# A change to a kernel

A Trainium2 kernel in raw Bass for eight cores. Each change is traced through the code before it is run; then its result is given, and at the end why.

## The inputs

From the reference program:

~~~python
kernel_name = 'mk_prb_d1_jaxref_1024_f3efc2'
def setup_inputs(seed: int = 0):
    np.random.seed(seed)
    _w = jnp.asarray
    def _L0_attn_setup():
        import jax, jax.numpy as jnp
        import numpy as np
        NUM_HEADS = 16
        DIM = 1024
        HARMONICS = 32
        B, L = (2, 2048)
        def holo_linear(x, basis, phase, amp):
            resonance = jnp.einsum('bli,hi->blh', x, basis)
            w = amp * jnp.cos(phase)
            return jnp.einsum('blh,oh->blo', resonance, w)
        key = jax.random.key(seed)
        ks = jax.random.split(key, 13)
        two_pi = 2.0 * np.pi
        def make_proj(k0, k1):
            basis = jax.random.normal(k0, (HARMONICS, DIM), dtype=jnp.float32)
            basis = basis / jnp.linalg.norm(basis, axis=1, keepdims=True)
            phase = jax.random.normal(k1, (DIM, HARMONICS), dtype=jnp.float32) * two_pi
            amp = jnp.ones((DIM, HARMONICS), dtype=jnp.float32) / HARMONICS
            return (basis, phase, amp)
        x = jax.random.normal(ks[0], (B, L, DIM), dtype=jnp.float32)
        bq, pq, aq = make_proj(ks[1], ks[2])
        bk, pk, ak = make_proj(ks[3], ks[4])
        bv, pv, av = make_proj(ks[5], ks[6])
        bo, po, ao = make_proj(ks[7], ks[8])
        return {'x': x, 'basis_q': bq, 'phase_q': pq, 'amp_q': aq, 'basis_k': bk, 'phase_k': pk, 'amp_k': ak, 'basis_v': bv, 'phase_v': pv, 'amp_v': av, 'basis_o': bo, 'phase_o': po, 'amp_o': ao}
    _L0_attn_in = _L0_attn_setup()
    def _L0_ffn_setup():
        import jax, jax.numpy as jnp
        import numpy as np
        B, S, D = (1, 2048, 1024)
        E, K, F = (8, 2, 1408)
        NS = 2
        SCALE = 2.5
        def _swiglu_mlp(x, wg, wu, wd):
            return jax.nn.silu(x @ wg) * (x @ wu) @ wd
        key = jax.random.key(seed)
        ks = jax.random.split(key, 8)
        s = 0.02
        return {'hidden_states': jax.random.normal(ks[0], (B, S, D), jnp.float32), 'gate_w': jax.random.normal(ks[1], (E, D), jnp.float32) * s, 'w_gate': jax.random.normal(ks[2], (E, D, F), jnp.float32) * s, 'w_up': jax.random.normal(ks[3], (E, D, F), jnp.float32) * s, 'w_down': jax.random.normal(ks[4], (E, F, D), jnp.float32) * s, 'sw_gate': jax.random.normal(ks[5], (D, F * NS), jnp.float32) * s, 'sw_up': jax.random.normal(ks[6], (D, F * NS), jnp.float32) * s, 'sw_down': jax.random.normal(ks[7], (F * NS, D), jnp.float32) * s}
    _L0_ffn_in = _L0_ffn_setup()
    _d = {
        "L0_attn_x": _L0_attn_in["x"],
        "L0_attn_basis_q": _L0_attn_in["basis_q"],
        "L0_attn_phase_q": _L0_attn_in["phase_q"],
        "L0_attn_amp_q": _L0_attn_in["amp_q"],
        "L0_attn_basis_k": _L0_attn_in["basis_k"],
        "L0_attn_phase_k": _L0_attn_in["phase_k"],
        "L0_attn_amp_k": _L0_attn_in["amp_k"],
        "L0_attn_basis_v": _L0_attn_in["basis_v"],
        "L0_attn_phase_v": _L0_attn_in["phase_v"],
        "L0_attn_amp_v": _L0_attn_in["amp_v"],
        "L0_attn_basis_o": _L0_attn_in["basis_o"],
        "L0_attn_phase_o": _L0_attn_in["phase_o"],
        "L0_attn_amp_o": _L0_attn_in["amp_o"],
        "L0_ffn_gate_w": _L0_ffn_in["gate_w"],
        "L0_ffn_w_gate": _L0_ffn_in["w_gate"],
        "L0_ffn_w_up": _L0_ffn_in["w_up"],
        "L0_ffn_w_down": _L0_ffn_in["w_down"],
        "L0_ffn_sw_gate": _L0_ffn_in["sw_gate"],
        "L0_ffn_sw_up": _L0_ffn_in["sw_up"],
        "L0_ffn_sw_down": _L0_ffn_in["sw_down"],
    }
    _x0 = _d["L0_attn_x"]
    _d["L0_attn_x"] = jax.random.normal(jax.random.fold_in(jax.random.key(seed), 1), (8, 2048, 1024), dtype=_x0.dtype)
    del _x0
    return _d
~~~

## The kernel

This version passes the check below. Parts that the changes do not touch are left out, as marked.

~~~python
import numpy as np
from contextlib import ExitStack
import concourse.bass as bass
import concourse.mybir as mybir
from concourse.bass_utils import run_bass_kernel_spmd
F32 = mybir.dt.float32
BF16 = mybir.dt.bfloat16
I32 = mybir.dt.int32
U32 = mybir.dt.uint32
AF = mybir.ActivationFunctionType
ALU = mybir.AluOpType
AX = mybir.AxisListType.X
T = 2048
D = 1024
NC8 = 8
NT = 16
NTG = 4
HARM = 32
E = 8
FE = 1408
NFM = 11
NFS = 22
BIG = 100.0
EPS_LN = 1e-5
TWO_PI = 6.283185307179586
HALF_PI = 1.5707963267948966
INV_2PI = 1.0 / TWO_PI
PI_LO = 3.1415925
MAIN_T = 8
OV = 4
OV_T = 4
NTILE = E * MAIN_T + OV * OV_T
NUNIT = E + OV
XN = 8
YN = 4
SKIP = 1048576.0
NSTEP = 256
NGRP = 11
PX_STEP = 24
OH_STEP = 40
def tiles_of(u):
    return MAIN_T if u < E else OV_T
def tile0(u):
    return u * MAIN_T if u < E else E * MAIN_T + (u - E) * OV_T
def blocks_of(u):
    return 2 if u < E else 1
def block0(u):
    return 2 * u if u < E else 2 * E + (u - E)
def spread(items, first, last, into):
    n = len(items)
    for k, it in enumerate(items):
        into[first + (k * (last - first)) // n].append(it)
def fill_plan():
    plan = [[] for _ in range(NSTEP + 1)]
    def gu(half):
        out = []
        for c in range(NFS):
            for tg in (2 * half, 2 * half + 1):
                out += [("G", c, tg), ("U", c, tg)]
        return out
    def down(tg):
        return [("D", tg * 4 + tt, d, part) for tt in range(4) for d in range(2)
                for part in range(3)]
    spread(gu(0), 1, 110, plan)
# ... lines 65 to 69 left out
    for qb in range(3):
        put = False
        for s in range(64 * (qb + 1) + 5, NSTEP):
            for k, it in enumerate(plan[s]):
                if not put and (it[0] != "D" or it[2] == 0 or it[3] == 0):
                    plan[s].insert(k, ("R", qb))
                    put = True
                    break
            if put:
                break
    plan[NSTEP] = down(3)
    plan[NSTEP].insert(2, ("R", 3))
    return plan
class Marks:
    def __init__(self):
        self.at = {}
    def __getitem__(self, key):
        return self.at.get(key, 1)
class Count:
    def __init__(self, marks, name):
        self.n = 0
        self.marks = marks
        self.name = name
    def up(self, *event):
        self.n += 1
        if event:
            self.marks.at[(self.name,) + event] = self.n
        return self.n
def build_once(M):
    nc = bass.Bass("TRN2", target_bir_lowering=False)
    x_h = nc.dram_tensor("x", [T, D], F32, kind="ExternalInput")
    basis = {p: nc.dram_tensor(f"basis_{p}", [HARM, D], F32, kind="ExternalInput")
             for p in "qkvo"}
    phase = {p: nc.dram_tensor(f"phase_{p}", [D, HARM], F32, kind="ExternalInput")
             for p in "qkvo"}
    amp = {p: nc.dram_tensor(f"amp_{p}", [D, HARM], F32, kind="ExternalInput")
           for p in "qkvo"}
    gate_w_h = nc.dram_tensor("gate_w", [E, D], F32, kind="ExternalInput")
    w_gate_h = nc.dram_tensor("w_gate", [E, D, FE], F32, kind="ExternalInput")
    w_up_h = nc.dram_tensor("w_up", [E, D, FE], F32, kind="ExternalInput")
    w_down_h = nc.dram_tensor("w_down", [E, FE, D], F32, kind="ExternalInput")
    sw_gate_h = nc.dram_tensor("sw_gate", [D, 2 * FE], F32, kind="ExternalInput")
    sw_up_h = nc.dram_tensor("sw_up", [D, 2 * FE], F32, kind="ExternalInput")
    sw_down_h = nc.dram_tensor("sw_down", [2 * FE, D], F32, kind="ExternalInput")
    out_h = nc.dram_tensor("out", [T, D], F32, kind="ExternalOutput")
    xn_h = nc.dram_tensor("xn", [T, D], BF16, kind="Internal")
    kept = [nc.dram_tensor(f"kept_{n}", [OV * 128, NC8 * FE], BF16, kind="Internal") for n in "gud"]
    base = (nc.sbuf_base + 31) // 32 * 32
    def at(name, shape, dtype, offset):
        return nc.alloc_sbuf_tensor_at(name, shape, dtype, offset=base + offset)
    K0 = 204800
    ident_bf = at("ident_bf", [128, 128], BF16, K0)
    ident_f = at("ident_f", [128, 128], F32, K0 + 256)
    wTo = at("wTo", [128, D], BF16, K0 + 768)
    Cpad = at("Cpad", [128, 4 * 128], BF16, K0 + 2816)
    rv = at("rv", [128, NT * HARM], BF16, K0 + 3840)
    ones32 = at("ones32", [128, 32], BF16, K0 + 4864)
    bias = at("bias", [128, 1], F32, K0 + 4928)
    lg_all = at("lg_all", [128, 128], F32, K0 + 4960)
    zeros = at("zeros", [128, 352], BF16, K0 + 7072)
    idxG = at("idxG", [128, NTILE], I32, K0 + 5472)
    wsl = at("wsl", [128, NTILE], F32, K0 + 6112)
    idxWG = at("idxWG", [128, OV], I32, K0 + 6432)
    idxO = at("idxO", [128, E], I32, K0 + 6464)
    nblk = at("nblk", [128, 2 * E + OV], I32, K0 + 6656)
    ntil = at("ntil", [128, NTILE], I32, K0 + 6752)
    xnT = at("xnT", [128, NC8 * T], BF16, 0)
    gring = [at(f"gring{b}", [128, 2 * NC8 * 256], BF16, 32768 + 8192 * b) for b in range(3)]
    rk4 = at("rk4", [128, T], BF16, 57344)
    rq = at("rq", [HARM, T], BF16, 65536)
    U = at("U", [128, 4 * 512], BF16, 61440)
    A = [at(f"A{qb}", [128, 4 * 512], BF16, 69632 + 4096 * qb) for qb in range(NTG)]
# ... lines 142 to 183 left out
    R_ = {n: at("r_" + n, [128, 128], F32, Q0 + 512 * k) for k, n in enumerate(r_names)}
    Q1 = Q0 + 512 * len(r_names)
    c16 = ("m1", "m2", "z", "a", "rw", "w1", "w2", "r1", "r2", "b1", "b2", "t1", "t2", "s1", "s2",
           "wb1", "wb2", "wc1", "wc2")
    C16 = {n: at("c_" + n, [128, 16], F32, Q1 + 64 * k) for k, n in enumerate(c16)}
    Q2 = Q1 + 64 * len(c16)
    i16 = [at(f"i16_{k}", [128, 16], I32, Q2 + 64 * k) for k in range(2)]
# ... lines 191 to 193 left out
    e8 = ("n", "ov", "vo", "bo", "t", "e8")
    E8 = {n: at("e_" + n, [128, 8], F32, Q4 + 32 * k) for k, n in enumerate(e8)}
    Q5 = Q4 + 32 * len(e8)
    v32 = ("ind", "t", "u", "vi")
    V32 = {n: at("v_" + n, [128, OV * E], F32, Q5 + 128 * k) for k, n in enumerate(v32)}
    Q6 = Q5 + 128 * len(v32)
    v4 = ("any", "ev", "mv", "t")
    V4 = {n: at("v4_" + n, [128, OV], F32, Q6 + 32 * k) for k, n in enumerate(v4)}
    Q7 = Q6 + 32 * len(v4)
    iotaP = at("iotaP", [128, 1], F32, Q7)
    lop1 = at("lop1", [128, 1], F32, Q7 + 32)
    nf = at("nf", [128, 2 * E + OV], F32, Q7 + 448)
    tf = at("tf", [128, NTILE], F32, Q7 + 544)
    tq = at("tq", [128, NTILE], F32, Q7 + 864)
    tq2 = at("tq2", [128, NTILE], F32, Q7 + 1184)
    iotaT = at("iotaT", [128, NTILE], F32, Q7 + 1504)
    Q8 = Q7 + 1824
    mb = at("mb", [128, 128], BF16, Q8)
    low = at("low", [128, 128], BF16, Q8 + 256)
    ones128 = at("ones128", [128, 128], BF16, Q8 + 512)
    OHb = [at(f"OHb{k}", [128, 128], BF16, Q8 + 768 + 256 * k) for k in range(4)]
    V = [at(f"V{k}", [128, 5 * NTILE], BF16, Q8 + 1792 + 800 * k) for k in range(4)]
    accT = at("accT", [128, 5 * NTILE], F32, Q8 + 4992)
    wG = [at(f"wG{b}", [128, NC8 * FE], BF16, 81920 * b) for b in range(2)]
    wU = [at(f"wU{b}", [128, NC8 * FE], BF16, 81920 * b + 22528) for b in range(2)]
    y = at("y", [128, YN * D], F32, 45056)
    sg = [at(f"sg{b}", [128, 512], BF16, 61440 + 1024 * b) for b in range(2)]
    xg = at("xg", [128, XN * D], BF16, 65536)
    wD = at("wD", [128, NFM * D], BF16, 126976)
    xT = [at(f"xT{b}", [128, NC8 * 1024], BF16, 149504 + 16384 * b) for b in range(2)]
    hT = at("hT", [128, NFM * 1024], BF16, 182272)
    def xTu(u):
        return xT[u % 2]
    s0 = ExitStack()
    q_hi = [s0.enter_context(nc.psum_tensor(f"q_hi{b}", [128, 1024], BF16)) for b in range(2)]
    q_lo = s0.enter_context(nc.psum_tensor("q_lo", [128, 1024], BF16))
    q_lg = s0.enter_context(nc.psum_tensor("q_lg", [128, 512], F32))
    q_rq = s0.enter_context(nc.psum_tensor("q_rq", [128, 512], F32))
    q_rk = s0.enter_context(nc.psum_tensor("q_rk", [128, 512], F32))
    q_A = [s0.enter_context(nc.psum_tensor(f"q_A{b}", [128, 512], F32)) for b in range(2)]
    s0.close()
    s1 = ExitStack()
    p_sc = s1.enter_context(nc.psum_tensor("p_sc", [128, 2048], F32))
    p_pv = s1.enter_context(nc.psum_tensor("p_pv", [128, 512], F32))
    p_sm = s1.enter_context(nc.psum_tensor("p_sm", [128, 512], F32))
    p_f = [s1.enter_context(nc.psum_tensor(f"p_f{b}", [128, 512], F32)) for b in range(2)]
# ... lines 240 to 244 left out
    plan = fill_plan()
    flat = [(s, it) for s in range(NSTEP + 1) for it in plan[s]]
    def bank_of(it):
        return {"G": 0, "U": 1, "R": 1, "PX": 0, "OH": 1}[it[0]] if it[0] != "D" else it[2]
    before = {}
    held = [None, None]
    for s, it in flat:
        b = bank_of(it)
        before[it] = held[b]
# ... lines 254 to 256 left out
    def v3(t_):
        return t_.ap().rearrange("p (i e) -> p i e", e=8)
    def b3(t_):
        return bass.AP(t_, 0, [[16, 128], [1, 16], [0, 8]])
    def e3(t_):
        return bass.AP(t_, 0, [[8, 128], [0, 16], [1, 8]])
    with ExitStack() as st_sem:
        def sem(name):
            return st_sem.enter_context(nc.semaphore(name))
        pe_done = sem("pe_done")
        vec_done = sem("vec_done")
        act_done = sem("act_done")
        pool_done = sem("pool_done")
# ... lines 270 to 276 left out
        out_sent = [sem(f"out_sent{b}") for b in range(2)]
        wgu_in = [sem(f"wgu_in{b}") for b in range(2)]
        wd_in = sem("wd_in")
        gu_kept = [sem(f"gu_kept{b}") for b in range(2)]
        d_kept = sem("d_kept")
        kept_clear = sem("kept_clear")
        xg_in = [sem(f"xg_in{b}") for b in range(XN)]
        y_in = [sem(f"y_in{b}") for b in range(YN)]
        y_sent = [sem(f"y_sent{b}") for b in range(YN)]
        def sync(e):
            for i in range(NT):
# ... lines 288 to 290 left out
                e.dma_start(x_t[i % 4][:, :], x_h[i * 128:(i + 1) * 128, :]
                            ).then_inc(x_in[i % 4], 16)
                if i >= 3:
                    j = i - 3
                    e.wait_ge(act_done, M["act", "hi", j])
                    e.dma_start(xn_h[j * 128:(j + 1) * 128, :], hi_t[j % 2][:, :]
                                ).then_inc(xn_sent[j % 2], 16)
            for j in range(NT - 3, NT):
                e.wait_ge(act_done, M["act", "hi", j])
                e.dma_start(xn_h[j * 128:(j + 1) * 128, :], hi_t[j % 2][:, :]
                            ).then_inc(xn_sent[j % 2], 16)
            e.wait_ge(vec_done, M["vec", "const"])
            for n, h in enumerate(kept):
                for q in range(OV):
                    e.wait_ge(pe_done, M["pe", "sc", 8 * (n * OV + q)])
                    e.dma_start(h[q * 128:(q + 1) * 128, :].rearrange("p (c j) -> p c j", j=352),
                                bass.AP(zeros, 0, [[352, 128], [0, NC8 * FE // 352], [1, 352]])
                                ).then_inc(kept_clear, 16)
            for i in range(2):
                e.dma_start(xo[i][:, :], x_h[i * 128:(i + 1) * 128, :]).then_inc(xo_in[i], 16)
            for i in range(NT):
                b = i % 2
                e.wait_ge(vec_done, M["vec", "evac", ("D", i, 1, 2)])
                e.dma_start(out_h[i * 128:(i + 1) * 128, :], xo[b][:, :]
                            ).then_inc(out_sent[b], 16)
                if i + 2 < NT:
                    e.wait_ge(out_sent[b], 16 * (i // 2 + 1))
                    e.dma_start(xo[b][:, :], x_h[(i + 2) * 128:(i + 3) * 128, :]
                                ).then_inc(xo_in[b], 16)
            for b in range(YN):
                e.wait_ge(y_sent[b], 16 * NTILE // YN)
        def gpsimd(g):
            C = Count(M, "pool")
            last_row = g.alloc_register("last_row")
            g.reg_mov(last_row, T - 1)
            last_kept = g.alloc_register("last_kept")
            g.reg_mov(last_kept, OV * 128 - 1)
            C.up("iota2d")
            g.iota(iota2d[:, :], [[1, 128]], channel_multiplier=-1,
                   allow_small_or_imprecise_dtypes=True).then_inc(pool_done, 1)
            for k, p in enumerate("qkvo"):
                g.dma_start(bas_bf[:, k * D:(k + 1) * D], basis[p][:, :]).then_inc(basis_in, 16)
            g.dma_start(gw_f[:, :], gate_w_h[:, :]).then_inc(basis_in, 16)
            def load_group(k):
                c0 = (k % NGRP) * 256
                b = k % 3
                for m, w in enumerate((sw_gate_h, sw_up_h)):
                    g.dma_start(gring[b][:, m * 2048:(m + 1) * 2048].rearrange(
                        "p (k f) -> p k f", k=NC8),
                        w[:, c0:c0 + 256].rearrange("(k p) f -> p k f", p=128)
                    ).then_inc(gu_in[b], 16)
# ... lines 342 to 360 left out
            for name, tile, pat, mult, first in (
# ... lines 362 to 365 left out
                    ("e8", E8["e8"][:, :], [[MAIN_T, 8]], 0, 0),
                    ("vi", V32["vi"].ap().rearrange("p (v e) -> p v e", e=8), [[1, OV], [0, 8]],
                     0, 0),
                    ("iotaT", iotaT[:, 0:E * MAIN_T].rearrange("p (e t) -> p e t", t=MAIN_T),
                     [[0, E], [128, MAIN_T]], 0, 0),
                    ("iotaT2", iotaT[:, E * MAIN_T:NTILE].rearrange("p (e t) -> p e t", t=OV_T),
                     [[0, OV], [128, OV_T]], 0, 0)):
                C.up("route_consts")
                g.iota(tile, pat, base=first, channel_multiplier=mult,
                       allow_small_or_imprecise_dtypes=True).then_inc(pool_done, 1)
            for k in range(3, 2 * NGRP):
                kk = k - 3
                half, c = kk // NGRP, (kk % NGRP) * 2 + 1
                g.wait_ge(pe_done, M["pe", "item", ("U", c, 2 * half + 1)])
                load_group(k)
                if k == 10:
                    g.wait_ge(vec_done, M["vec", "tables"])
                    g.wait_ge(pe_done, M["pe", "item", ("OH", NT - 1)])
                    for q in range(2):
                        g.dma_start(
                            Dw[:, q * 11 * D:(q + 1) * 11 * D].rearrange("p (c d) -> p c d", c=11),
                            sw_down_h[q * FE:(q + 1) * FE, :].rearrange("(c p) d -> p c d", p=128)
                        ).then_inc(dw_in, 16)
            def load_w(u, m):
                b = u % 2
                w, h = ((wG, w_gate_h), (wU, w_up_h))[m]
                if u < E:
                    g.dma_start(w[b][:, :], h[u].rearrange("(p c) f -> p (c f)", c=NC8)
                                ).then_inc(wgu_in[b], 16)
                else:
                    g.indirect_dma_start(
                        w[b][:, :], None, kept[m][:, :],
                        bass.IndirectOffsetOnAxis(ap=idxWG[:, u - E:u - E + 1].bitcast(U32), axis=0),
                        bounds_check=last_kept, oob_is_err=False).then_inc(wgu_in[b], 16)
            def load_d(u):
                if u < E:
                    g.dma_start(wD[:, :].rearrange("p (c d) -> p c d", c=NFM),
                                w_down_h[u].rearrange("(c p) d -> p c d", p=128)
                                ).then_inc(wd_in, 16)
                else:
                    g.indirect_dma_start(
                        wD[:, :], None, kept[2][:, :],
                        bass.IndirectOffsetOnAxis(ap=idxWG[:, u - E:u - E + 1].bitcast(U32),
                                                  axis=0),
                        bounds_check=last_kept, oob_is_err=False).then_inc(wd_in, 16)
            def keep(u):
                b = u % 2
                where = bass.IndirectOffsetOnAxis(ap=idxO[:, u:u + 1].bitcast(U32), axis=0)
                g.wait_ge(wgu_in[b], 32 * (u // 2 + 1))
                g.wait_ge(kept_clear, 16 * 3 * OV)
                for w, h in ((wG, kept[0]), (wU, kept[1])):
                    g.indirect_dma_start(h[:, :], where, w[b][:, :], None,
                                         bounds_check=last_kept, oob_is_err=False
                                         ).then_inc(gu_kept[b], 16)
                g.wait_ge(wd_in, 16 * (u + 1))
                g.indirect_dma_start(kept[2][:, :], where, wD[:, :], None,
                                     bounds_check=last_kept, oob_is_err=False).then_inc(d_kept, 16)
            def gathers(u):
                for t in range(tiles_of(u)):
                    a = tile0(u) + t
                    if a >= XN:
                        g.wait_ge(pe_done, M["pe", "xT", a - XN])
                    g.indirect_dma_start(
                        xg[:, (a % XN) * D:(a % XN + 1) * D], None, xn_h[:, :],
                        bass.IndirectOffsetOnAxis(ap=idxG[:, a:a + 1].bitcast(U32), axis=0),
                        bounds_check=last_row, oob_is_err=False).then_inc(xg_in[a % XN], 16)
            def rows_out(a):
                g.indirect_dma_start(
                    y[:, (a % YN) * D:(a % YN + 1) * D], None, out_h[:, :],
                    bass.IndirectOffsetOnAxis(ap=idxG[:, a:a + 1].bitcast(U32), axis=0),
                    bounds_check=last_row, oob_is_err=False).then_inc(y_in[a % YN], 16)
            g.wait_ge(pe_done, M["pe", "sc", 191])
            C.up("xg_clear")
            g.memset(xg[:, :], 0.0).then_inc(pool_done, 1)
            g.wait_ge(pool_done, M["pool", "xg_clear"])
            g.wait_ge(xn_sent[0], 16 * NT // 2)
            g.wait_ge(xn_sent[1], 16 * NT // 2)
            gathers(0)
            g.wait_ge(pe_done, M["pe", "item", ("U", NFS - 1, 3)])
            load_w(0, 0)
            load_w(0, 1)
            g.wait_ge(pe_done, M["pe", "sc", NSTEP - 1])
            C.up("y_clear")
            g.memset(y[:, :], 0.0).then_inc(pool_done, 1)
            gathers(1)
            g.wait_ge(pe_done, M["pe", "merged"])
            for u in range(NUNIT):
                if u:
                    g.wait_ge(pe_done, M["pe", "down", u - 1])
                    if u < E + 1:
                        g.wait_ge(d_kept, 16 * u)
                load_d(u)
                if u + 1 < NUNIT:
                    if u:
                        g.wait_ge(pe_done, M["pe", "gu", u - 1])
                        if u < E + 1:
                            g.wait_ge(gu_kept[(u - 1) % 2], 32 * ((u - 1) // 2 + 1))
                    if u == E - 1:
                        keep(u)
                        g.wait_ge(gu_kept[0], 32 * E // 2)
                        g.wait_ge(gu_kept[1], 32 * E // 2)
                    load_w(u + 1, 0)
                if u == 0:
                    g.wait_ge(pool_done, M["pool", "y_clear"])
                    g.wait_ge(out_sent[0], 16 * NT // 2)
                    g.wait_ge(out_sent[1], 16 * NT // 2)
                else:
                    for b in range(YN):
                        g.wait_ge(y_sent[b], 16 * tile0(u) // YN)
                for t in range(YN):
                    rows_out(tile0(u) + t)
                if u + 1 < NUNIT:
                    load_w(u + 1, 1)
                if u + 2 < NUNIT:
                    gathers(u + 2)
                if u < E - 1:
                    keep(u)
                for t in range(tiles_of(u)):
                    a = tile0(u) + t
                    g.wait_ge(vec_done, M["vec", "y", a])
                    g.indirect_dma_start(
                        out_h[:, :],
                        bass.IndirectOffsetOnAxis(ap=idxG[:, a:a + 1].bitcast(U32), axis=0),
                        y[:, (a % YN) * D:(a % YN + 1) * D], None,
                        bounds_check=last_row, oob_is_err=False).then_inc(y_sent[a % YN], 16)
                    if 2 <= t and t + 2 < tiles_of(u):
                        g.wait_ge(y_sent[(a + 2) % YN], 16 * ((a + 2) // YN))
                        rows_out(a + 2)
        def vector(v):
            C = Count(M, "vec")
            def own():
                if C.n:
                    v.wait_ge(vec_done, C.n)
            v.wait_ge(pool_done, M["pool", "iota2d"])
            C.up()
            v.tensor_single_scalar(ident_bf[:], iota2d[:], 0.0, ALU.is_equal).then_inc(vec_done, 1)
            C.up()
            v.tensor_single_scalar(ident_f[:], iota2d[:], 0.0, ALU.is_equal).then_inc(vec_done, 1)
            C.up()
            v.memset(onesrow[:], 1.0).then_inc(vec_done, 1)
# ... lines 506 to 509 left out
            C.up()
            v.memset(zeros[:], 0.0).then_inc(vec_done, 1)
            C.up()
            v.memset(epsln[:], EPS_LN).then_inc(vec_done, 1)
# ... lines 514 to 529 left out
            v.tensor_copy(bask4.ap().rearrange("p (c r h) -> p c r h", c=NC8, r=4),
                          bass.AP(q_hi[0], 256, [[1024, 128], [32, 8], [0, 4], [1, 32]])
                          ).then_inc(vec_done, 1)
            C.up()
# ... lines 534 to 556 left out
            def norms(i):
                b = i % 2
                v.wait_ge(act_done, M["act", "sqrt", i])
                if i >= 2:
                    v.wait_ge(act_done, M["act", "hi", i - 2])
                    v.wait_ge(pool_done, M["pool", "xf", i - 2])
                C.up()
                v.reciprocal(rs_t[b][:, :], sd_t[b][:, :]).then_inc(vec_done, 1)
                own()
                C.up("stat", i)
                v.scalar_tensor_tensor(nm_t[b][:, :], mv_t[b][:, 0:1], -1.0, rs_t[b][:, :],
                                       ALU.mult, ALU.mult).then_inc(vec_done, 1)
# ... lines 569 to 689 left out
            def routing():
# ... lines 691 to 711 left out
                for m, mk in (("m1", mk1), ("m2", mk2)):
# ... lines 713 to 723 left out
                    C.up()
                    v.tensor_reduce(c["a"][:], v3(eq), AX, ALU.min).then_inc(vec_done, 1)
                    yield
                    own()
# ... lines 728 to 760 left out
                for k, (m, w) in enumerate((("m1", "w1"), ("m2", "w2"))):
# ... lines 762 to 779 left out
                    C.up()
                    v.tensor_copy(c["wc1" if k == 0 else "wc2"][:], c["t1"][:]).then_inc(vec_done, 1)
                    C.up()
                    v.tensor_copy(c["wb1" if k == 0 else "wb2"][:], wbf[3 * k + 1][:]
# ... lines 784 to 787 left out
                yield PX_STEP
                v.wait_ge(pe_done, M["pe", "item", ("PX",)])
                own()
                C.up()
# ... lines 792 to 884 left out
                for i in range(NT):
                    if i:
                        v.wait_ge(pe_done, M["pe", "item", ("OH", i - 1)])
                        own()
                        C.up("evac", ("OH", i - 1))
# ... lines 890 to 894 left out
                    for k in range(2):
                        b_, s_, w_ = ("b1", "s1", "w1") if k == 0 else ("b2", "s2", "w2")
                        o = (2 * i + k) % 4
                        if i >= 2:
                            v.wait_ge(pe_done, M["pe", "item", ("OH", i - 2)])
                        if k == 0:
                            own()
# ... lines 902 to 912 left out
                    yield OH_STEP + 3 * i
                v.wait_ge(pe_done, M["pe", "item", ("OH", NT - 1)])
                own()
                C.up("evac", ("OH", NT - 1))
                v.tensor_tensor(accT[:], accT[:], p_f[1][:, 0:400], ALU.add).then_inc(vec_done, 1)
                yield
                N = NTILE
# ... lines 920 to 961 left out
                def over_v(t_):
                    return bass.AP(t_, 0, [[8, 128], [0, OV], [1, 8]])
# ... lines 964 to 1048 left out
            def evac(it):
                if it[0] in ("PX", "OH"):
                    return
                v.wait_ge(pe_done, M["pe", "item", it])
                if it[0] == "G":
                    _, c, tg = it
# ... lines 1055 to 1059 left out
                elif it[0] == "U":
# ... lines 1061 to 1067 left out
                    if c == 0 and tg >= 2:
                        v.wait_ge(pe_done, M["pe", "item", ("D", (tg - 2) * 4 + 3, 1, 2)])
                    C.up("evac", it)
                    v.scalar_tensor_tensor(hS[tg % 2][:, c * 512:(c + 1) * 512], silu_t[:], 0.5,
# ... lines 1072 to 1084 left out
            def head_group(q):
                gq = q % 4
                v.wait_ge(pe_done, M["pe", "pv", q * 16 + 15])
                if gq == 0 and q:
                    v.wait_ge(pe_done, M["pe", "item", ("R", q // 4 - 1)])
                own()
                C.up()
# ... lines 1092 to 1095 left out
                for h in range(3):
                    own()
                    C.up()
                    v.reciprocal(sum_t[:, h * 176:min(h * 176 + 176, 512)],
                                 sum_t[:, h * 176:min(h * 176 + 176, 512)]).then_inc(vec_done, 1)
                    yield
                own()
# ... lines 1103 to 1120 left out
            for u in range(NUNIT):
                for cf in range(NFM):
                    for blk in range(blocks_of(u)):
# ... lines 1124 to 1126 left out
                        if k == 0:
                            v.wait_ge(pe_done, M["pe", "down", u - 1] if u else M["pe", "merged"])
                            if u == 0:
                                for b in range(2):
# ... lines 1131 to 1136 left out
                for t in range(tiles_of(u)):
                    a = tile0(u) + t
                    v.wait_ge(y_in[a % YN], 16 * (a // YN + 1))
                    for d in range(2):
                        v.wait_ge(pe_done, M["pe", "dn", a, d])
# ... lines 1142 to 1145 left out
        def scalar(s):
            C = Count(M, "act")
            def own():
                if C.n:
                    s.wait_ge(act_done, C.n)
# ... lines 1151 to 1180 left out
            def root(i):
                s.wait_ge(vec_done, M["vec", "aggr", i])
                if i >= 2:
                    s.wait_ge(vec_done, M["vec", "stat", i - 2])
                C.up("sqrt", i)
                s.activation(sd_t[i % 2][:, :], mv_t[i % 2][:, 1:2], AF.Sqrt, bias=epsln[:]
                             ).then_inc(act_done, 1)
# ... lines 1188 to 1213 left out
            for st in range(NSTEP):
                s.wait_ge(pe_done, M["pe", "sc", st])
                if st >= 2:
                    s.wait_ge(pe_done, M["pe", "pv", st - 2])
# ... lines 1218 to 1220 left out
                for it in plan[st]:
                    if it[0] == "G":
                        _, c, tg = it
                        s.wait_ge(pe_done, M["pe", "item", it])
                        if tanh_before is not None:
                            s.wait_ge(vec_done, M["vec", "evac", tanh_before])
# ... lines 1227 to 1247 left out
        def rows_T(s, C, u, t):
            a = tile0(u) + t
            s.wait_ge(pe_done, M["pe", "xT", a])
            if t == 0 and u >= 2:
                s.wait_ge(pe_done, M["pe", "gu", u - 2])
            C.up("xT", a)
            s.activation(xTu(u).ap().rearrange("p (c t) -> p c t", c=NC8)[:, :, t * 128:(t + 1) * 128],
                         p_dn[t % 2].bitcast(BF16).rearrange(
                             "p (c t) -> p c t", c=NC8), AF.Copy).then_inc(act_done, 1)
        def tensor(t):
            C = Count(M, "pe")
# ... lines 1259 to 1275 left out
            def logits(i):
# ... lines 1277 to 1290 left out
                if i % 4 == 3:
# ... lines 1292 to 1309 left out
                    for gq in range(4):
                        if gq >= 2:
                            t.wait_ge(act_done, M["act", "A", tg, 0]) if gq == 2 else \
                                t.wait_ge(vec_done, M["vec", "A", tg, 1])
                        elif tg:
                            t.wait_ge(act_done, M["act", "A", tg - 1, 2]) if gq == 0 else \
                                t.wait_ge(vec_done, M["vec", "A", tg - 1, 3])
                        C.up("A", tg, gq)
# ... lines 1318 to 1375 left out
            M.at["pe", "prologue"] = C.n
            def item(it):
                if before[it] is not None and not (it[0] == "D" and it[3]):
                    t.wait_ge(vec_done, M["vec", "evac", before[it]])
# ... lines 1380 to 1426 left out
            def scores(st):
                qb, gq, kc = st // 64, (st // 16) % 4, st % 16
                if st:
                    t.wait_ge(act_done, M["act", "exp", st - 1])
                for j in range(4):
                    mm = t.matmul(p_sc[:, j * 512:(j + 1) * 512],
                                  rk4[32 * j:32 * j + 32, kc * 128:(kc + 1) * 128],
                                  A[qb][32 * j:32 * j + 32, gq * 512:(gq + 1) * 512],
                                  start=True, stop=True, tile_position=(32 * j, 0))
                C.up("sc", st)
                mm.then_inc(pe_done, 1)
# ... lines 1438 to 1468 left out
            def transposes(a, u, tt):
                t.wait_ge(xg_in[a % XN], 16 * (a // XN + 1))
                if tt >= 2:
                    t.wait_ge(act_done, M["act", "xT", a - 2])
                else:
                    if u >= 2:
                        last = tile0(u - 2) + tiles_of(u - 2) - 1
                        t.wait_ge(vec_done, M["vec", "y", last])
                    elif u == 1:
                        t.wait_ge(act_done, M["act", "xT", tile0(0) + tiles_of(0) - 2 + tt])
                    else:
                        for k in fill_end:
                            t.wait_ge(vec_done, M["vec", "evac", k])
# ... lines 1482 to 1488 left out
                mm.then_inc(pe_done, 1)
            for tt in range(tiles_of(0)):
                transposes(tile0(0) + tt, 0, tt)
            for u in range(NUNIT):
                b = u % 2
                for blk in range(blocks_of(u)):
                    col = block0(u) + blk
                    t.reg_load(ncol, nblk[0:1, col:col + 1])
                    t.move_shape([sh_blk[blk]],
                                 [[(one, ncol), (one, one), (one, one), (one, one)]])
                for cf in range(NFM):
                    for blk in range(blocks_of(u)):
                        k = cf * blocks_of(u) + blk
                        pb = p_gu[k % 3]
                        if k == 0:
                            t.wait_ge(wgu_in[b], 32 * (u // 2 + 1))
                            t.wait_ge(act_done, M["act", "xT", tile0(u) + tiles_of(u) - 1])
                        if k >= 3:
                            t.wait_ge(vec_done, M["vec", "h", u, k - 3])
                        elif u:
                            a = tile0(u - 1) + (3, 2, 7 if u <= E else 1)[k]
                            t.wait_ge(vec_done, M["vec", "y", a])
                        for m, w in enumerate((wG, wU)):
                            for c in range(NC8):
                                x0 = c * 1024 + blk * 512
                                mm = t.matmul(
                                    pb[m].shape_from_register(sh_blk[blk]),
                                    w[b][:, c * FE + cf * 128: c * FE + cf * 128 + 128],
                                    xTu(u)[:, x0:x0 + 512].shape_from_register(sh_blk[blk]),
                                    start=(c == 0), stop=(c == NC8 - 1))
                            C.up("gate" if m == 0 else "up", u, k)
                            mm.then_inc(pe_done, 1)
                    if u + 1 < NUNIT and 3 <= cf and cf - 3 < tiles_of(u + 1):
                        transposes(tile0(u + 1) + cf - 3, u + 1, cf - 3)
                M.at["pe", "gu", u] = C.n
                t.wait_ge(wd_in, 16 * (u + 1))
                for tt in range(tiles_of(u)):
                    a = tile0(u) + tt
                    t.reg_load(ncol, ntil[0:1, a:a + 1])
                    t.move_shape([sh_til], [[(one, ncol), (one, one), (one, one), (one, one)]])
                    blk = tt // 4
                    if tt % 4 == 0:
                        t.wait_ge(vec_done, M["vec", "h", u, (NFM - 1) * blocks_of(u) + blk])
                    if tt == 0:
                        if u + 1 < NUNIT:
                            t.wait_ge(act_done, M["act", "xT",
                                                  tile0(u + 1) + tiles_of(u + 1) - 1])
                    for d in range(2):
                        if tt >= 4:
                            prev = a - 4 if tt < 6 else a - 2
                            if d == 0:
                                t.wait_ge(vec_done, M["vec", "y", prev])
                        elif d == 0 and tt:
                            t.wait_ge(vec_done, M["vec", "h", u, blocks_of(u) * NFM - 1])
                        for c in range(NFM):
                            mm = t.matmul(
                                dn_bank[tt][d].shape_from_register(sh_til),
                                hT[:, c * 1024 + tt * 128: c * 1024 + tt * 128 + 128],
                                wD[:, c * D + d * 512: c * D + d * 512 + 512
                                      ].shape_from_register(sh_til),
                                start=(c == 0), stop=(c == NFM - 1))
                        C.up("dn", a, d)
                        mm.then_inc(pe_done, 1)
# ... lines 1552 to 1559 left out
def build_nc():
    marks = Marks()
    build_once(marks)
    nc = build_once(marks)
    mybir.codegen_inst_isa_subclasses(nc)
    return nc
_NC_CACHE = None
def kernel(**inputs):
    global _NC_CACHE
    if _NC_CACHE is None:
        _NC_CACHE = build_nc()
# ... lines 1571 to 1592 left out
~~~

## The check

Each version is built for the chip and then run in the instruction-level simulator with its race detector on. The run must end, and the outputs must be finite and agree with the reference within bounds. A version can fail by a data race, a semaphore race, a deadlock, NaN or inf, wrong values, a read of memory that it has not written, or a refusal by the build. The simulator fills memory that was never written with NaN and refuses most reads of bytes that still belong to an earlier tile.

## Change 1, to the kernel above

~~~diff
--- before.py
+++ after.py
@@ -32,7 +32,7 @@
 NTILE = E * MAIN_T + OV * OV_T
 NUNIT = E + OV
 XN = 8
-YN = 4
+YN = 5
 SKIP = 1048576.0
 NSTEP = 256
 NGRP = 11
@@ -113,7 +113,8 @@
     sw_down_h = nc.dram_tensor("sw_down", [2 * FE, D], F32, kind="ExternalInput")
     out_h = nc.dram_tensor("out", [T, D], F32, kind="ExternalOutput")
     xn_h = nc.dram_tensor("xn", [T, D], BF16, kind="Internal")
-    kept = [nc.dram_tensor(f"kept_{n}", [OV * 128, NC8 * FE], BF16, kind="Internal") for n in "gud"]
+    kept_gu = nc.dram_tensor("kept_gu", [OV * 128, 2 * NC8 * FE], BF16, kind="Internal")
+    kept_d = nc.dram_tensor("kept_d", [OV * 128, NFM * D], BF16, kind="Internal")
     base = (nc.sbuf_base + 31) // 32 * 32
     def at(name, shape, dtype, offset):
         return nc.alloc_sbuf_tensor_at(name, shape, dtype, offset=base + offset)
@@ -214,14 +215,15 @@
     OHb = [at(f"OHb{k}", [128, 128], BF16, Q8 + 768 + 256 * k) for k in range(4)]
     V = [at(f"V{k}", [128, 5 * NTILE], BF16, Q8 + 1792 + 800 * k) for k in range(4)]
     accT = at("accT", [128, 5 * NTILE], F32, Q8 + 4992)
-    wG = [at(f"wG{b}", [128, NC8 * FE], BF16, 81920 * b) for b in range(2)]
-    wU = [at(f"wU{b}", [128, NC8 * FE], BF16, 81920 * b + 22528) for b in range(2)]
+    wGU = [at(f"wGU{b}", [128, 2 * NC8 * FE], BF16, 81920 * b) for b in range(2)]
     y = at("y", [128, YN * D], F32, 45056)
-    sg = [at(f"sg{b}", [128, 512], BF16, 61440 + 1024 * b) for b in range(2)]
+    sg = [at(f"sg{b}", [128, 512], BF16, K0 + 768 + 1024 * b) for b in range(2)]
     xg = at("xg", [128, XN * D], BF16, 65536)
     wD = at("wD", [128, NFM * D], BF16, 126976)
     xT = [at(f"xT{b}", [128, NC8 * 1024], BF16, 149504 + 16384 * b) for b in range(2)]
     hT = at("hT", [128, NFM * 1024], BF16, 182272)
+    def gu_count(u):
+        return 32 * (u // 2 + 1) if u < E else 16 * E + 16 * ((u - E) // 2 + 1)
     def xTu(u):
         return xT[u % 2]
     s0 = ExitStack()
@@ -300,12 +302,13 @@
                 e.dma_start(xn_h[j * 128:(j + 1) * 128, :], hi_t[j % 2][:, :]
                             ).then_inc(xn_sent[j % 2], 16)
             e.wait_ge(vec_done, M["vec", "const"])
-            for n, h in enumerate(kept):
+            for n, (h, w) in enumerate(((kept_gu, 0), (kept_gu, NC8 * FE), (kept_d, 0))):
                 for q in range(OV):
                     e.wait_ge(pe_done, M["pe", "sc", 8 * (n * OV + q)])
-                    e.dma_start(h[q * 128:(q + 1) * 128, :].rearrange("p (c j) -> p c j", j=352),
-                                bass.AP(zeros, 0, [[352, 128], [0, NC8 * FE // 352], [1, 352]])
-                                ).then_inc(kept_clear, 16)
+                    e.dma_start(h[q * 128:(q + 1) * 128, w:w + NC8 * FE].rearrange(
+                        "p (c j) -> p c j", j=352),
+                        bass.AP(zeros, 0, [[352, 128], [0, NC8 * FE // 352], [1, 352]])
+                    ).then_inc(kept_clear, 16)
             for i in range(2):
                 e.dma_start(xo[i][:, :], x_h[i * 128:(i + 1) * 128, :]).then_inc(xo_in[i], 16)
             for i in range(NT):
@@ -388,13 +391,14 @@
                         ).then_inc(dw_in, 16)
             def load_w(u, m):
                 b = u % 2
-                w, h = ((wG, w_gate_h), (wU, w_up_h))[m]
+                n = NC8 * FE
                 if u < E:
-                    g.dma_start(w[b][:, :], h[u].rearrange("(p c) f -> p (c f)", c=NC8)
+                    g.dma_start(wGU[b][:, m * n:(m + 1) * n],
+                                (w_gate_h, w_up_h)[m][u].rearrange("(p c) f -> p (c f)", c=NC8)
                                 ).then_inc(wgu_in[b], 16)
-                else:
+                elif m == 0:
                     g.indirect_dma_start(
-                        w[b][:, :], None, kept[m][:, :],
+                        wGU[b][:, :], None, kept_gu[:, :],
                         bass.IndirectOffsetOnAxis(ap=idxWG[:, u - E:u - E + 1].bitcast(U32), axis=0),
                         bounds_check=last_kept, oob_is_err=False).then_inc(wgu_in[b], 16)
             def load_d(u):
@@ -404,21 +408,20 @@
                                 ).then_inc(wd_in, 16)
                 else:
                     g.indirect_dma_start(
-                        wD[:, :], None, kept[2][:, :],
+                        wD[:, :], None, kept_d[:, :],
                         bass.IndirectOffsetOnAxis(ap=idxWG[:, u - E:u - E + 1].bitcast(U32),
                                                   axis=0),
                         bounds_check=last_kept, oob_is_err=False).then_inc(wd_in, 16)
             def keep(u):
                 b = u % 2
                 where = bass.IndirectOffsetOnAxis(ap=idxO[:, u:u + 1].bitcast(U32), axis=0)
-                g.wait_ge(wgu_in[b], 32 * (u // 2 + 1))
+                g.wait_ge(wgu_in[b], gu_count(u))
                 g.wait_ge(kept_clear, 16 * 3 * OV)
-                for w, h in ((wG, kept[0]), (wU, kept[1])):
-                    g.indirect_dma_start(h[:, :], where, w[b][:, :], None,
-                                         bounds_check=last_kept, oob_is_err=False
-                                         ).then_inc(gu_kept[b], 16)
+                g.indirect_dma_start(kept_gu[:, :], where, wGU[b][:, :], None,
+                                     bounds_check=last_kept, oob_is_err=False
+                                     ).then_inc(gu_kept[b], 16)
                 g.wait_ge(wd_in, 16 * (u + 1))
-                g.indirect_dma_start(kept[2][:, :], where, wD[:, :], None,
+                g.indirect_dma_start(kept_d[:, :], where, wD[:, :], None,
                                      bounds_check=last_kept, oob_is_err=False).then_inc(d_kept, 16)
             def gathers(u):
                 for t in range(tiles_of(u)):
@@ -459,11 +462,11 @@
                     if u:
                         g.wait_ge(pe_done, M["pe", "gu", u - 1])
                         if u < E + 1:
-                            g.wait_ge(gu_kept[(u - 1) % 2], 32 * ((u - 1) // 2 + 1))
+                            g.wait_ge(gu_kept[(u - 1) % 2], 16 * ((u - 1) // 2 + 1))
                     if u == E - 1:
                         keep(u)
-                        g.wait_ge(gu_kept[0], 32 * E // 2)
-                        g.wait_ge(gu_kept[1], 32 * E // 2)
+                        g.wait_ge(gu_kept[0], 16 * E // 2)
+                        g.wait_ge(gu_kept[1], 16 * E // 2)
                     load_w(u + 1, 0)
                 if u == 0:
                     g.wait_ge(pool_done, M["pool", "y_clear"])
@@ -471,13 +474,15 @@
                     g.wait_ge(out_sent[1], 16 * NT // 2)
                 else:
                     for b in range(YN):
-                        g.wait_ge(y_sent[b], 16 * tile0(u) // YN)
-                for t in range(YN):
+                        g.wait_ge(y_sent[b], 16 * ((tile0(u) + YN - 1 - b) // YN))
+                for t in range(min(YN, tiles_of(u))):
                     rows_out(tile0(u) + t)
                 if u + 1 < NUNIT:
                     load_w(u + 1, 1)
-                if u + 2 < NUNIT:
+                if u + 2 < NUNIT and u != E:
                     gathers(u + 2)
+                if u == E - 1:
+                    gathers(E + 2)
                 if u < E - 1:
                     keep(u)
                 for t in range(tiles_of(u)):
@@ -488,9 +493,10 @@
                         bass.IndirectOffsetOnAxis(ap=idxG[:, a:a + 1].bitcast(U32), axis=0),
                         y[:, (a % YN) * D:(a % YN + 1) * D], None,
                         bounds_check=last_row, oob_is_err=False).then_inc(y_sent[a % YN], 16)
-                    if 2 <= t and t + 2 < tiles_of(u):
-                        g.wait_ge(y_sent[(a + 2) % YN], 16 * ((a + 2) // YN))
-                        rows_out(a + 2)
+                    n = a + YN - 2
+                    if 2 <= t and t + YN - 2 < tiles_of(u):
+                        g.wait_ge(y_sent[n % YN], 16 * (n // YN))
+                        rows_out(n)
         def vector(v):
             C = Count(M, "vec")
             def own():
@@ -1501,19 +1507,20 @@
                         k = cf * blocks_of(u) + blk
                         pb = p_gu[k % 3]
                         if k == 0:
-                            t.wait_ge(wgu_in[b], 32 * (u // 2 + 1))
+                            t.wait_ge(wgu_in[b], gu_count(u))
                             t.wait_ge(act_done, M["act", "xT", tile0(u) + tiles_of(u) - 1])
                         if k >= 3:
                             t.wait_ge(vec_done, M["vec", "h", u, k - 3])
                         elif u:
                             a = tile0(u - 1) + (3, 2, 7 if u <= E else 1)[k]
                             t.wait_ge(vec_done, M["vec", "y", a])
-                        for m, w in enumerate((wG, wU)):
+                        for m in range(2):
                             for c in range(NC8):
                                 x0 = c * 1024 + blk * 512
                                 mm = t.matmul(
                                     pb[m].shape_from_register(sh_blk[blk]),
-                                    w[b][:, c * FE + cf * 128: c * FE + cf * 128 + 128],
+                                    wGU[b][:, (m * NC8 + c) * FE + cf * 128:
+                                           (m * NC8 + c) * FE + cf * 128 + 128],
                                     xTu(u)[:, x0:x0 + 512].shape_from_register(sh_blk[blk]),
                                     start=(c == 0), stop=(c == NC8 - 1))
                             C.up("gate" if m == 0 else "up", u, k)
~~~

### Trace

1. The hunks in order.
   - `YN` goes from 4 to 5. This changes the size of `y`, the number of `y_in`/`y_sent` semaphores, and every `% YN` and `// YN`.
   - `kept` becomes `kept_gu` (rows of 2*8*1408 elements) and `kept_d`.
   - `wG`/`wU` become `wGU`. `sg` moves from 61440 to K0+768. `gu_count` is new.
   - The clearing loop of `kept` writes column slices, with 12 DMAs as before.
   - `load_w` issues one indirect load for overflow units, at m == 0.
   - `load_d` and `keep` use the new names; `gu_kept` counts 16 per unit.
   - The `y_sent` waits, the first `rows_out` loop, the gather order and the later `rows_out` calls are reworked.
   - TensorE waits on `gu_count(u)` and reads slices of `wGU`.

2. `wGU` layout. Each is 2*8*1408*2 = 45056 bytes. `wGU0` is 0..45056 and `wGU1` is 81920..126976. The old `wU` began 22528 after `wG`, so the same bytes are covered. The slice `(m * NC8 + c) * FE + cf * 128` with m=1, c=0 starts at element 11264, byte 22528. The last slice, m=1, c=7, cf=10, ends at 15*1408+1408 = 22528 elements, the row end. This closes.

3. `wgu_in` counts. Units 0,2,4,6 add 32 each to semaphore 0, giving 128. `gu_count(6)` is 32*4 = 128. Unit 8 adds 16: 128+16 = 144. Unit 10 expects 160. Units 9 and 11 match on semaphore 1. Does the single load at m=0 overwrite an up half still in use? It follows `g.wait_ge(pe_done, M["pe", "gu", u - 1])`, which covers both halves. For u+1=8 it also follows `gu_kept[0]` at 64, met by four keeps of 16. This closes.

4. DRAM clear. `w` is 0 and then 11264 for `kept_gu`, and 0 for `kept_d`, where NFM*D = 11264 = 32*352. All columns of all 512 rows are written, and `kept_clear` reaches 16*12, which `keep` awaits as 16*3*OV. The overflow load follows the completion waits on both `gu_kept`. `load_d(8)` follows `d_kept` at 128. This closes.

5. `y_sent` and `y_in` arithmetic for five slots. At u=1, tile0=8: slots 0,1,2 have carried two tiles and slots 3,4 one. The wait gives (8+4-0)//5=2, (8+4-2)//5=2, (8+4-3)//5=1, as needed. The final wait is 16*80//5 = 256, which is 16 tiles in each slot. In unit 0, `rows_out` covers tiles 0..4, then t=2,3,4 give n=5,6,7. For n=5 the wait is 16 on slot 0, the scatter of tile 0, issued at t=0. For n=7 it is 16 on slot 2, tile 2, issued at t=2. An overflow unit loads `min(5, 4)` = 4 tiles, and `t + 3 < 4` never holds with t at least 2. This closes for the printed lines; VectorE's own y operand lines (1142 to 1145) are left out.

6. Gather order. At u=7 `gathers(9)` runs for tiles 68..71, waiting on xT 60..63. Then `gathers(10)` runs for 72..75, waiting on xT 64..67. Could Pool block PE here? xT 64..67 belong to unit 8, transposed while PE runs unit 7's gate and up matmuls. Those need weights loaded at u=6, rows of unit 8 gathered at u=6, and y of unit 6, whose rows Pool has already loaded and scattered. None needs a Pool instruction later than the gather. u=8 skips; u=9 gathers 11. No cycle.

7. `sg` at K0+768..K0+2816 lies exactly over `wTo`, and `Cpad` starts at 2816. Does any use of `wTo` remain when `sg` is written? `sg` belongs to the gate results of the expert phase, after the merged part of PE's program. The lines that use `wTo` and write `sg` are left out, so only that much can be said. No overlap with `Cpad` arises.

8. Size and neighbours of `y`. `y` at 45056 with YN*D*4 bytes was 16384, ending at 61440. It is now 20480, ending at 65536, where `xg` begins. The later overlap with `xg` is nil, and the old `sg` home is vacated. But which earlier tenant holds 61440..65536? `U = at("U", [128, 4 * 512], BF16, 61440)` has 4*512*2 = 4096 bytes, exactly 61440..65536. The fifth y slot is therefore all of `U`.

9. When is the new slot first written? By Pool:
   `g.wait_ge(pe_done, M["pe", "sc", NSTEP - 1])`
   `g.memset(y[:, :], 0.0)`
   The wait is for score step 255 only. `rk4`, at 57344..61440, is read by `scores`, so that wait covers the old end of `y`. Does it cover `U`?

10. The life of `U`. It has four blocks of 512, one per gq of a query block. `head_group` for gq == 0 waits `M["pe", "item", ("R", q // 4 - 1)]` before it writes on, so a buffer filled by four head groups is read by item R of that block. The write lines (1092 to 1120) and PE's R lines are left out; the shape and this wait identify `U` as that buffer. For the last block, q=15 starts only after `M["pe", "pv", q * 16 + 15]` = pv 255. pv 255 uses the exponentials of score step 255, so it is later than sc 255. Item `("R", 3)` is in `plan[NSTEP]`, inserted after two of the last D items, so it too follows sc 255.

11. Does anything order the memset against these? Between the sc 255 wait and the memset there is only `C.up("y_clear")`. The wait for `merged` stands after the memset and after `gathers(1)`. In the printed lines, nothing on VectorE or TensorE waits for `y_clear`; Pool waits for it at u == 0. So VectorE's write for head group 15 and PE's read in R 3 are unordered with Pool's memset. The Trainium skill's overview page states that engines run in parallel and that unsynchronised access to the same memory is a real hazard. The memset can also zero the head groups 12 to 14 already in `U`, giving wrong attention output in the last query block.

12. Could the placement of `xg` hide this? Its memset waits for sc 191 and covers 65536..81920, `rq` and A0..A2; it does not touch `U`. The old `sg` over `U` was written only in the expert phase. Neither orders the y memset.

13. Weighing: the counts, new DRAM layout, gather order and overflow loads close. The enlarged `y` is cleared over `U` after the final score step, while the last head group and R 3 have still to use it. The missing order does not depend on schedule, and the race detector meets it before outputs are compared. The residual doubt is the omitted lines that touch `U`. The forecast is a data race, with wrong values as the consequence.

Verdict before the run: it fails with a data race (chance of passing: 6 in 100).

### Result

The version failed with a data race.

~~~text
RaceCondition: Single-core race (core 0)
WRITE(U_64) without proper synchronization with prior op WRITE(y_196) which is Pool instruction #108, but this WRITE is only synchronized with Pool instructions through #56.
Prior Instruction I-417 :  PL Memset out=[dt.float32@y_196_set:[[5120, 128], [1, 5120]]] mode=Const constant=0  update:S[pool_done]++1
Current Instruction I-3010 : DVE TensorCopy out=[dt.bfloat16@U_64_set+1536:[[2048, 128], [1, 512]]] in=[dt.float32@p_pv_set:[[512, 128], [1, 512]]]  update:S[vec_done]++1
~~~

## Trying a fix

Step 11 found it: the prior operation is Pool's memset of y_196, and the current one is VectorE's tensor_copy from p_pv into U_64+1536, the fourth block of U. The memset needs to follow R 3's read, so Pool waits for `merged` before it.

~~~diff
--- before.py
+++ after.py
@@ -448,5 +448,5 @@
             load_w(0, 0)
             load_w(0, 1)
-            g.wait_ge(pe_done, M["pe", "sc", NSTEP - 1])
+            g.wait_ge(pe_done, M["pe", "merged"])
             C.up("y_clear")
             g.memset(y[:, :], 0.0).then_inc(pool_done, 1)
~~~

`merged` likely ends PE's merged program, after R 3, whose wait on VectorE carries the copy's order. Pool has issued `gathers(0)` and both loads of unit 0 before it, and nothing printed before `merged` needs `y_clear`, so no deadlock is expected. No count or space changes. What remains is the left-out users of `wTo`, `sg` and `y`, which the first fault may hide; the counts of five slots close. Chance of passing: 88 in 100.

The patched version passed the check.

The run bears out that the clear of `y` had to come later and shows no second fault; the patched version was not run on a chip. The patch cures the fault with more order than needed: a wait for item `("R", 3)` would likely do. Waiting for `merged` also orders the clear after the merged items that follow R 3. That R 3 reads `U`, and that `merged` follows it, rest on left-out lines.

## Why change 1 failed

The deciding rule, from the Trainium skill's overview, is that engines run in parallel and need a semaphore between them over shared memory. In the passing kernel `y` ended at 61440, where `U` begins, so a wait that covered the last reader of `rk4` was enough for the clear. A chip could be harmed: the clear can zero finished groups before R 3 reads them (not run).

The trace in hindsight. Steps 8 to 11 decided it, and they hold. Step 10 identified `U` partly by its shape, because the writing lines are left out; the message confirms a DVE write from `p_pv` into it. Step 7 left `sg` over `wTo` open, and step 12's claim about when the old `sg` was written also rests on left-out lines. The new `sg` placement stays in the patched version, so the simulator found no conflict there. The wrong values forecast as a consequence were not run.

To carry over. When a ring buffer gains a slot at a fixed SBUF offset, list every earlier tensor in the added bytes. Then check that the waits before the first write to those bytes, here the clear, cover the last write and read of each, not just those under the old extent.
